# A change to a kernel

A Trainium2 kernel in raw Bass. Each change is traced through the code before it is run; then its result is given, and at the end why.

## The kernel

This version passes the check below. Parts that the changes do not touch are left out, as marked.

~~~python
from contextlib import ExitStack
import concourse.bass as bass
from concourse import mybir
F32 = mybir.dt.float32
F32R = mybir.dt.float32r
BF16 = mybir.dt.bfloat16
I32 = mybir.dt.int32
ALU = mybir.AluOpType
ACT = mybir.ActivationFunctionType
AX = mybir.AxisListType
ds = bass.ds
P = 128
LN_EPS = 1e-5
BIG = 1.0e30
def apart(eng, passed):
    eng.sem_inc(passed, 1)
class Tickets:
    def __init__(self, eng, sem, base=0):
        self.eng, self.sem, self.base, self.n = eng, sem, base, 0
    def done(self, ins):
        ins.then_inc(self.sem, 1)
        self.n += 1
        return self.n
    def need(self, ticket):
        self.eng.wait_ge(self.sem, self.base + ticket)
    def link(self, ins):
        self.need(self.done(ins))
def bass_two_layers(nc, x, W1, b1, W2, b2, W3, b3, Wr, Wg, Wu, Wd, WkT, WqT, WvT, WuT, kln_w, kln_b, qln_w, qln_b,
                    cent, ebias, Ws_up, Ws_down, W_up, W_down, out):
    B, L, D = x.shape
    T = B * L
    NT = T // P
# ... lines 33 to 38 left out
    SUB = 4
# ... lines 40 to 48 left out
    with ExitStack() as ctx:
        def sb(name, shape, dt):
            return ctx.enter_context(nc.sbuf_tensor(name, shape, dt))
# ... lines 52 to 54 left out
        bank = [ps[:, i, :] for i in range(8)]
        x_res = sb("x_res", [P, NT, D], F32)
        ident = sb("ident", [P, P], F32)
        eps_c = sb("eps_c", [P, 1], F32)
# ... lines 59 to 61 left out
        mv = sb("mv", [P, 2, SUB, 2], F32)
        lnv = sb("lnv", [P, 2, SUB], F32)
        rstd = sb("rstd", [P, 2, SUB], F32)
# ... lines 65 to 82 left out
        bias = sb1("bias", [P, 2, M1], F32)
# ... lines 84 to 106 left out
        base = sb1("base", [P, E1], F32)
# ... lines 108 to 139 left out
        E2, F2 = cent.shape[1], W_up.shape[2]
# ... lines 141 to 148 left out
        wst = sb("wst", [P, 2, WC], F32)
        shf = sb("shf", [P, F2 + D], F32)
        shh = sb("shh", [P, F2 + D], F32R)
        shl = sb("shl", [P, F2 + D], F32R)
        cen_s = sb("cen_s", [P, E2], F32)
        ebi = sb("ebi", [P, E2], F32)
        attn = ExitStack()
        def sb2(name, shape, dt):
            return attn.enter_context(nc.sbuf_tensor(name, shape, dt))
        H = 16
        S = D // H
        HW = 32
        KA, QA = 2, 2
        KS = 3 * S
# ... lines 163 to 176 stand in the diff
        crs = sb2("crs", [P, 2], F32)
        xc = sb2("xc", [P, 2, D], F32)
        xch = sb2("xch", [P, 2, P], F32R)
        xcl = sb2("xcl", [P, 2, P], F32R)
        zs = sb2("zs", [P, 2, 2, 3 * D], F32)
        ms = sb2("ms", [P, 2 * H], F32)
        csq = sb2("csq", [P, 2, 2 * D], F32)
        vsm = sb2("vsm", [P, 2, 2 * H], F32)
# ... lines 185 to 197 stand in the diff
        ot = sb2("ot", [P, 2, 4, 2 * P], F32)
        rc = sb2("rc", [P, 2, H], F32)
        oo = sb2("oo", [P, 2, D], F32)
        ooT = sb2("ooT", [P, 2, P], F32)
        attn.close()
# ... lines 203 to 209 stand in the diff
        bi = sb("bi", [P, SUB, E2], F32)
        m8 = sb("m8", [P, SUB, 8], F32)
        mr = sb("mr", [P, SUB, E2], F32)
        g4 = sb("g4", [P, 6, SUB, E2], F32)
# ... lines 214 to 219 stand in the diff
        hl4 = sb("hl4", [P, 3, TT], F32R)
        oT4 = sb("oT4", [P, TT], F32)
        y4 = sb("y4", [P, 2, SUB, D], F32)
        NU = NP2 + 1
        x_in = [sem(f"x_in{i}") for i in range(4)]
# ... lines 225 to 229 left out
        dve_passed, pool_passed = sem("dve_passed"), sem("pool_passed")
# ... lines 231 to 249 left out
        wd_done, sh_in, sh_done, d_const = (sem(n) for n in (
            "w2_parts", "shared_in", "shared_parts", "d_const"))
        act_d, dve_d = sem("act_d"), sem("dve_d")
        dve_s = sem("dve_s")
        d_mv, d_rs, d_xn, d_T, d_Tc, d_hl, d_af, d_afc, d_ex, d_cs, d_cT, d_cw = (sem(n) for n in (
            "ln4_stats", "ln4_rstd", "ln4_out", "ln4_T", "ln4_T_copied", "x4_parts", "r2_logits", "r2_copied", "r2_exp",
            "r2_weights", "r2_T", "r2_done"))
        u_up, u_cw, u_sg, u_h, u_hh, u_hl, u_dn, u_oT, u_y, u_T = (sem(n) for n in (
# ... lines 258 to 261 left out
        c_mv, c_rs, c_xn, c_xT, c_xh, c_xl, c_z, c_zs, c_cen, c_sq, c_vs, c_rq, c_n, c_wb, c_nh, c_lo, c_dup, c_vp = (
# ... lines 263 to 265 left out
        c_T, c_qT, c_kT, c_S1, c_mx, c_nm, c_T2, c_q2, c_S2, c_P, c_PV, c_OT, c_F1, c_F2, c_F3, c_F4, c_F5, c_F6 = (
# ... lines 267 to 270 left out
        QU = E1 * I1 // (NPIECE // 2 - 1)
        QC = E1 * JC // (NPIECE // 2 - 1)
# ... lines 273 to 277 left out
        DVE_S, DVE_D = 4, 19
# ... lines 279 to 289 left out
        def tiles_of(eng, tile):
            last = T // TT - 1
            tile(0, 0, None, True, True)
            tile(1, 1, (0, 0, 0), True, True)
            with eng.Fori(1, (last - 1) // 2) as it:
                tile(it * 2, 0, (it * 2 - 1, 1, it - 1), True, True)
# ... lines 296 to 301 stand in the diff
            if u % 2:
                eng.wait_ge(u_hlp, t * (NU // 2) + u // 2 + 1)
            else:
                eng.wait_ge(u_hl, t * (NU - NU // 2) + u // 2 + 1)
        def rows(h, n):
            return slice((h % 4) * HW, (h % 4) * HW + n)
# ... lines 308 to 311 left out
        def heads4(v, c):
            return v[:, :, c * D:(c + 1) * D].rearrange("p u (h s) -> p u h s", h=H)
        def over_both(w, c):
            return w[:, c, :, :].rearrange("p h s -> p (h s)").unsqueeze(1).broadcast_to([P, 2, D])
# ... lines 316 to 320 left out
        def _(sp_):
            for i in range(4):
                n = NT // 4
                sp_.dma_start(x_res[:, i * n:(i + 1) * n, :], x_tok[:, i * n:(i + 1) * n, :]).then_inc(x_in[i], 16)
            for o, src in ((0, W1), (D, W2), (D + N, W3)):
                sp_.dma_start(w123[:, o:o + src.shape[1]], src).then_inc(small_in, 16)
            for r in range(2):
                for o, src in ((0, b1), (D, b2), (D + N, b3)):
                    n = src.shape[0]
                    sp_.dma_start(bias[:, r, o:o + n],
                                  src.rearrange("(a n) -> a n", a=1).broadcast_to([P, n])).then_inc(small_in, 16)
# ... lines 332 to 338 left out
            def load_block(b, u):
                src = sp_.value_load(blk_src[0:1, ds(b, 1)], min_val=0, max_val=(E1 - 1) * REG + T)
                sp_.dma_start(xb[:, u, :], xs[ds(src, P), :]).then_inc(xb_in[u], 16)
            for u in range(4):
                sp_.sem_inc(ys_out[u], 16)
            def store_block(b, u):
                sp_.wait_ge(yb_r, b + 1)
                sp_.dma_start(ys[ds(b * P, P), :], yb[:, u, :]).then_inc(ys_out[u], 16)
            sp_.wait_ge(tails, 1)
            for e in range(E1):
                first_row = sp_.value_load(tail[0:1, e:e + 1], min_val=0, max_val=(E1 - 1) * REG + T)
                sp_.dma_start(xs[ds(first_row, P), :], zrow[:, :]).then_inc(tails_in, 16)
# ... lines 351 to 373 left out
            sp_.dma_start(wuT[:, :], WuT).then_inc(c_in, 16)
            for j, w in enumerate((qln_w, kln_w, qln_b, kln_b)):
                sp_.dma_start(ln8[:, j, :], w.rearrange("(a n) -> a n", a=1).broadcast_to([P, S])).then_inc(c_in, 16)
            sp_.dma_start(shf[:, 0:F2], Ws_up).then_inc(sh_in, 16)
            sp_.dma_start(shf[0:F2, F2:F2 + D], Ws_down).then_inc(sh_in, 16)
            sp_.dma_start(cen_s[:, :], cent).then_inc(sh_in, 16)
# ... lines 380 to 400 left out
        def _(pool):
# ... lines 402 to 414 left out
            own.done(pool.affine_select(out=ident[:, :], in_=ident[:, :], compare_op=ALU.not_equal, fill=1.0,
                                        base=0, pattern=[[-1, P]], channel_multiplier=1))
            own.done(pool.affine_select(out=trif[:, :], in_=trif[:, :], compare_op=ALU.is_gt, fill=0.0,
                                        base=0, pattern=[[1, P]], channel_multiplier=-1))
# ... lines 419 to 438 left out
            def gather(b, p):
# ... lines 440 to 442 left out
                pool.tensor_copy(gps[:, p, :], gpi[:, ds(b * (2 * K1), 2 * K1)]).then_inc(gps_r, 1)
# ... lines 444 to 459 left out
            own.done(pool.affine_select(out=identb[:, :], in_=identb[:, :], compare_op=ALU.not_equal, fill=1.0,
                                        base=0, pattern=[[-1, P]], channel_multiplier=1))
            own.done(pool.affine_select(out=mskf[:, 0, :], in_=mskf[:, 0, :], compare_op=ALU.is_ge, fill=-BIG,
                                        base=0, pattern=[[-1, P]], channel_multiplier=1))
            own.done(pool.affine_select(out=mskf[:, 1, :], in_=mskf[:, 1, :], compare_op=ALU.is_ge, fill=-BIG,
                                        base=0, pattern=[[1, P]], channel_multiplier=-1))
# ... lines 466 to 468 left out
            def p1_pool(b, p):
                pool.wait_ge(c_rq, b + 1)
                for n, c in ((1, 1), (2, 0)):
                    cols = slice(c * D, (c + 1) * D)
                    pool.tensor_tensor(heads4(nq[:, 0, :, :], c), heads4(zs[:, p, :, :], c),
                                       rq[:, :, c * H:(c + 1) * H].unsqueeze(3).broadcast_to([P, 2, H, S]),
                                       op=ALU.mult).then_inc(c_n, 1)
                    pool.wait_ge(c_n, b * 2 + n)
                    pool.tensor_tensor(nq[:, 1, :, cols], nq[:, 0, :, cols], over_both(lnw, c), op=ALU.mult).then_inc(pool_w, 1)
                    pool.wait_ge(pool_w, b * 2 + n)
                    pool.tensor_tensor(nq[:, 0, :, cols], nq[:, 1, :, cols], over_both(lnb, c), op=ALU.add).then_inc(c_wb, 1)
            def p1_low(b, p):
# ... lines 481 to 484 left out
                for n, dst, c, o in ((1, ks, 1, S), (2, qs, 0, 2 * S)):
                    pool.wait_ge(c_nh, b * 2 + n)
                    apart(pool, pool_passed)
                    pool.tensor_tensor(dst[:, p, :, :, o:o + S], heads4(nq[:, 0, :, :], c),
                                       dst[:, p, :, :, 0:S].bitcast(F32), op=ALU.subtract).then_inc(c_lo, 1)
            def p2_pool(b, p):
                if not isinstance(b, int) or b >= 2:
                    pool.wait_ge(c_PV, (b - 1) * 4)
                    apart(pool, pool_passed)
                pool.tensor_copy(vp[:, p, :, :, 0:S],
                                 zs[:, p, :, 2 * D:3 * D].rearrange("p u (h s) -> p u h s", h=H)).then_inc(c_vp, 1)
            def parts(c, p, loads):
                pool.wait_ge(w_in[p], loads)
                apart(pool, pool_passed)
                pool.tensor_copy(wh[:, ds(c * WC, WC)], wst[:, p, :]).then_inc(pool_h, 1)
                pool.wait_ge(pool_h, c + 1)
# ... lines 501 to 506 stand in the diff
                if A:
                    gather(i + 4, p)
                if isinstance(i, int) and i == -2:
                    for zeros in (qs[:, :, :, :, :], kz[:, 0, :, :, :], kz[:, 1, :, :, :]):
                        pool.memset(zeros.bitcast(F32), 0.0).then_inc(c_const, 1)
                if M:
                    p2_pool(i + 1, 1 - p)
                if E:
                    parts(i, p, (half + 1) * (16 * WC // D))
# ... lines 516 to 536 stand in the diff
                    apart(pool, pool_passed)
                    pool.tensor_tensor(hl4[:, u % 3, :], h4[:, u % 3, :], hh4[:, u % 3, :].bitcast(F32),
                                       op=ALU.subtract).then_inc(u_hlp, 1)
            tiles_of(pool, pool_tile)
        @block.scalar
        def _(act):
# ... lines 543 to 545 left out
            def rstd_of(own, bufs, ready, stats, n):
                m, l, r = bufs
                act.wait_ge(stats, n + 1)
                own.link(act.activation(l[:, :], m[:, :, 1], ACT.Ln, bias=eps_c[:, 0:1]))
                act.activation(r[:, :], l[:, :], ACT.Exp, scale=-0.5).then_inc(ready, 1)
            def copy_T(dst, first_bank, ready, made, n, s):
                act.wait_ge(made, 2 * n + s + 1)
                act.activation(dst[:, s, :, :].rearrange("p k d -> p (k d)"), bank[first_bank + s][:, :],
                               ACT.Copy).then_inc(ready, 1)
            def w_high(k, arrived, n, src, hi):
                act.wait_ge(arrived, 16 * n)
                act.activation(hi, src, ACT.Copy).then_inc(w_hi, 1)
            def act_round(k, one, two):
                own1, own2 = Tickets(act, act_own, k * ACT_1), Tickets(act, act_own2, (k - 1) * ACT_2)
                r = k - 1
                cols, chunks = slice(r * QU, r * QU + QU), slice(r * QC, r * QC + QC)
# ... lines 562 to 571 left out
                if one:
                    for s in range(2):
# ... lines 574 to 579 left out
                        act.activation(sp[:, s, 0, :, :], sp[:, s, 1, :, :], ACT.Ln, bias=1.0).then_inc(sp1, 1)
                    assert own1.n == ACT_1, own1.n
                if two:
                    act.wait_ge(df2, r + 1)
                    act.activation(r1[:, 4, :], r1[:, 3, :], ACT.Exp).then_inc(ex2, 1)
                    if r >= 2:
                        act.wait_ge(scat[r % 2], SCATTERED * (r // 2))
                    for s in range(2):
                        act.activation(xo[:, r % 2, s * SUB:(s + 1) * SUB, :], xm[:, s, :, :], ACT.Copy).then_inc(xo_r, 1)
# ... lines 589 to 594 left out
            def x_hi(b, v):
                act.wait_ge(xT_r, b + 1)
                act.activation(xbh[:, v, :], bank[0][:, 0:D], ACT.Copy).then_inc(xh_r, 1)
# ... lines 598 to 600 left out
            def h_hi(b, v):
                act.wait_ge(hT_r, b + 1)
                act.activation(hh[:, v, :], bank[2 + v][:, 0:IP], ACT.Copy).then_inc(hh_r, 1)
# ... lines 604 to 619 left out
                    silu(b, b % 2)
                h_hi(b - 1, (b - 1) % 2)
            act.wait_ge(c_in, 16 * 8)
            act.wait_ge(c_cen, 1)
# ... lines 624 to 629 stand in the diff
                b1, b2 = i + 1, i + 2
                def exp(g):
                    if E:
                        act.wait_ge(c_S2, i * 4 + g + 1)
                        if g >= 2 or not isinstance(i, int) or i > 0:
                            act.wait_ge(c_PV, i * 4 + g - 1)
                        act.activation(pt[:, g % 2, 0:2, :, :].rearrange("p b j k -> p (b j k)"),
                                       ps[:, 0:2, :].rearrange("p b k -> p (b k)"), ACT.Exp).then_inc(c_P, 1)
                        act.activation(pt[:, g % 2, 2, :, :].rearrange("p j k -> p (j k)"), bank[2], ACT.Exp).then_inc(c_P, 1)
                def out_copy(g):
                    if E:
                        act.wait_ge(c_PV, i * 4 + g + 1)
                        act.activation(ot[:, p, g, :], bank[6][:, 0:2 * P], ACT.Copy).then_inc(c_OT, 1)
                def q2_copy(b, c):
                    act.wait_ge(c_T2, 2 * b + c + 1)
                    act.activation(q2T[:, 2 * c:2 * c + 2, :].rearrange("p g t -> p (g t)"), bank[7], ACT.Copy).then_inc(
                        c_q2 if c else c_q2d, 1)
                def z_copy(u):
                    if P1:
                        act.wait_ge(c_z, 2 * b2 + u + 1)
                        act.activation(zs[:, p, u, :], bank[7][:, 0:3 * D], ACT.Copy).then_inc(c_zs, 1)
                def doubled(n, dst, c, again):
                    act.wait_ge(c_wb, b2 * 2 + n)
                    act.activation(dst[:, p, :, :, 0:S], heads4(nq[:, 0, :, :], c), ACT.Copy).then_inc(c_nh, 1)
                    act.activation(dst[:, p, :, :, again:again + S], heads4(nq[:, 0, :, :], c), ACT.Copy).then_inc(c_dup, 1)
# ... lines 655 to 658 left out
                if M:
                    act.wait_ge(c_T3, b1 + 1)
                    act.activation(kz[rows(0, KR), 1 - p, :, 0, :], two_banks(3, rows(0, KR)), ACT.Copy)
                if P1:
                    act.wait_ge(c_xT, b2 + 1)
                    act.activation(xch[:, :, :], bank[7][:, 0:2 * P].rearrange("p (u t) -> p u t", u=2),
                                   ACT.Copy).then_inc(c_xh, 1)
                if M:
                    for j in range(1, KA):
                        ins = act.activation(kz[rows(j, KR), 1 - p, :, j, :], two_banks(3, rows(j, KR)), ACT.Copy)
                    ins.then_inc(c_kz, 1)
# ... lines 670 to 675 stand in the diff
                    act.activation(cln[:, :], cmv[:, :, 1], ACT.Ln, bias=eps_c[:, 0:1]).then_inc(act_c, 1)
                    act.wait_ge(act_c, i + 4)
                    act.activation(crs[:, :], cln[:, :], ACT.Exp, scale=-0.5).then_inc(c_rs, 1)
                squares(0)
                exp(1)
                z_copy(1)
                squares(1)
                out_copy(0)
# ... lines 684 to 689 stand in the diff
                    act.wait_ge(act_c2, b2 + 1)
                    act.activation(rq[:, :, :], rql[:, :, :], ACT.Exp, scale=-0.5).then_inc(c_rq, 1)
                exp(2)
                out_copy(2)
                if isinstance(i, int) and i == -2:
                    act.wait_ge(c_const, 4)
                if P1:
                    doubled(1, ks, 1, 2 * S)
                if F:
                    act.wait_ge(c_F3, i)
                    act.activation(ooT[:, :, :], bank[7][:, 0:2 * P].rearrange("p (u t) -> p u t", u=2),
                                   ACT.Copy).then_inc(c_F4, 1)
                exp(3)
# ... lines 703 to 730 stand in the diff
                if u == 0:
                    if not (isinstance(t, int) and t == 0):
                        is_split(act, t, -3)
                    act.activation(h4[r, u % 3, :], bank[u % 3][r, :], ACT.Silu).then_inc(u_sg0, 1)
                else:
                    act.activation(sg4[r, u % 3, :], bank[u % 3][r, :], ACT.Silu).then_inc(u_sg, 1)
            def e_hi(t, u):
                r = slice(0, F2 if u == 0 else P)
# ... lines 739 to 746 left out
                act.activation(hh4[r, u % 3, :], h4[r, u % 3, :], ACT.Copy).then_inc(u_hh, 1)
            def out_copy4(t, p):
                act.wait_ge(u_dn, (t + 1) * NU)
                act.activation(oT4[:, :], bank[5 + 2 * p][:, :], ACT.Copy).then_inc(u_oT, 1)
# ... lines 751 to 772 left out
        def _(dve):
# ... lines 774 to 776 left out
            def stats(own, s, t0, ready):
                for k in range(SUB):
                    last = own.done(dve.bn_stats(out=st[:, s, k, :], in_=x_res[:, ds(t0 + k, 1), :]))
                own.need(last)
                apart(dve, dve_passed)
                for k in range(SUB):
                    ins = dve.bn_aggr(out=mv[:, s, k, :], in_=st[:, s, k, :])
                ins.then_inc(ready, 1)
# ... lines 785 to 802 left out
            def dve_round(k, one, two):
# ... lines 804 to 875 left out
                cols, chunks = slice((r - 1) * QU, r * QU), slice((r - 1) * QC, r * QC)
# ... lines 877 to 995 left out
            def x_lo(b, v):
                dve.wait_ge(xh_r, b + 1)
                dve.tensor_tensor(xbl[:, v, :], bank[0][:, 0:D], xbh[:, v, :].bitcast(F32),
                                  op=ALU.subtract).then_inc(xl_r, 1)
            def h_of(b, v):
                dve.wait_ge(sg_r, b + 1)
                dve.tensor_tensor(hb[:, v, 0:I1], sg[:, v, :], bank[6 + v][:, 0:I1], op=ALU.mult).then_inc(h_r, 1)
            def h_lo(b, v, first):
# ... lines 1004 to 1006 left out
                dve.tensor_tensor(hl[:, v, :], bank[2 + v][:, 0:IP], hh[:, v, :].bitcast(F32),
                                  op=ALU.subtract).then_inc(hl_r, 1)
            def y_out(b, u, again):
# ... lines 1010 to 1012 left out
                dve.tensor_reduce(yb[:, u, :], bank[1][:, 0:2 * D].rearrange("p (h d) -> p d h", h=2),
                                  axis=AX.X, op=ALU.add).then_inc(yb_r, 1)
# ... lines 1015 to 1037 left out
            def add_rows(b, p, loads):
                for u in range(2):
                    dve.wait_ge(yg_in[2 * p + u], loads)
                for c in range(K1):
                    for u in range(2):
# ... lines 1043 to 1045 left out
                        dve.scalar_tensor_tensor(x_res[:, t, :], yg[:, 2 * p + u, c:c + 1, :], wgt[:, t, c],
                                                 x_res[:, t, :], ALU.mult, ALU.add).then_inc(x2_half if c == 0 else x2_r, 1)
            for u in range(4):
                dve.wait_ge(ys_out[u], 16 * (NBLK // 4 + 1))
            dve.sem_inc(c_F6, 1)
            dve.memset(idr[:, 0, :].bitcast(F32), 0.0)
            dve.memset(idr[:, 2, :].bitcast(F32), 0.0).then_inc(c_w, 1)
            dve.wait_ge(c_in, 16 * 8)
            own = Tickets(dve, dve_c1)
            wqk = wqkv[:, 0:2 * D].rearrange("p (g s) -> p g s", s=S)
            own.link(dve.tensor_reduce(ms[:, :], wqk, axis=AX.X, op=ALU.add))
            dve.scalar_tensor_tensor(wqk, ms[:, :].unsqueeze(2).broadcast_to([P, 2 * H, S]), -1.0 / S, wqk,
                                     ALU.mult, ALU.add).then_inc(c_cen, 1)
            dve.wait_ge(c_w, 3)
            dve.tensor_tensor(wql[:, :], wqkv[:, :], wqh[:, :].bitcast(F32), op=ALU.subtract).then_inc(c_w, 1)
            scale = 1.0 / float(S) ** 0.5
            for j, (dst, c) in enumerate(((lnw, 0), (lnw, 1), (lnb, 0), (lnb, 1))):
                ins = dve.tensor_scalar(dst[:, c, :, :], ln8[:, j, :].unsqueeze(1).broadcast_to([P, H, S]),
# ... lines 1064 to 1069 stand in the diff
                    if F:
                        dve.wait_ge(c_F1, 2 * i - 1 + u)
                        o = bank[7][:, :].rearrange("p (h w) -> p h w", w=HW)
                        dve.reciprocal(rc[:, u, :], o[:, :, S]).then_inc(dve_cf, 1)
                        dve.wait_ge(dve_cf, 2 * i - 1 + u)
                        dve.tensor_tensor(oo[:, u, :].rearrange("p (h s) -> p h s", h=H), o[:, :, 0:S],
                                          rc[:, u, :].unsqueeze(2).broadcast_to([P, H, S]), op=ALU.mult).then_inc(c_F2, 1)
                def maxima(g):
                    if M:
                        dve.wait_ge(c_S1, b1 * 4 + g + 1)
                        for u, o in ((0, bank[3].rearrange("p (j k) -> p j k", j=4)),
                                     (1, ps[:, 4:6, :].rearrange("p b (j k) -> p (b j) k", j=2))):
                            ins = dve.tensor_reduce(nm[:, u, 4 * g:4 * g + 4], o, axis=AX.X, op=ALU.max, negate=True)
                        ins.then_inc(c_mx, 1)
                def place_maxima(c):
                    hs = slice(8 * c, 8 * c + 8)
                    dve.wait_ge(c_mx, b1 * 4 + 2 * c + 2)
                    dve.tensor_scalar(nmh[:, :, hs], nm[:, :, hs], 0.0, None, ALU.add).then_inc(dve_nm, 1)
                    dve.wait_ge(dve_nm, b1 * 2 + c + 1)
                    dve.tensor_copy(qs[:, 1 - p, :, hs, KS], nmh[:, :, hs].bitcast(F32))
                    dve.tensor_tensor(qs[:, 1 - p, :, hs, KS + 1], nm[:, :, hs], nmh[:, :, hs].bitcast(F32),
                                      op=ALU.subtract).then_inc(c_nm, 1)
# ... lines 1092 to 1100 left out
                if P1:
                    dve.wait_ge(c_xh, b2 + 1)
                    dve.tensor_tensor(xcl[:, :, :], bank[7][:, 0:2 * P].rearrange("p (u t) -> p u t", u=2),
                                      xch[:, :, :].bitcast(F32), op=ALU.subtract).then_inc(c_xl, 1)
# ... lines 1105 to 1122 left out
                if G:
                    dve.wait_ge(c_rs, b3 + 1)
                    for u in range(2):
                        ins = dve.tensor_scalar(xc[:, u:u + 1, :], x_res[:, ds(b3 * 2 + u, 1), :], cmv[:, u, 0:1],
                                                crs[:, u:u + 1], ALU.subtract, ALU.mult)
                    ins.then_inc(c_xn, 1)
                if P1:
                    dve.wait_ge(c_sq, b2 * 2 + 2)
                    dve.tensor_reduce(vsm[:, :, :], csq[:, :, :].rearrange("p u (g s) -> p u g s", s=S),
                                      axis=AX.X, op=ALU.add).then_inc(c_vs, 1)
# ... lines 1133 to 1141 stand in the diff
                if F:
                    dve.wait_ge(c_F5, i)
# ... lines 1144 to 1223 stand in the diff
                if u >= 3 or not (isinstance(t, int) and t == 0):
                    is_split(dve, t, u - 3)
                dve.tensor_tensor(h4[:, u % 3, :], sg4[:, u % 3, :], bank[3 + u % 2][:, :], op=ALU.mult).then_inc(u_h, 1)
            def e_lo(t, u):
                if u % 2:
                    return
                r = slice(0, F2 if u == 0 else P)
                dve.wait_ge(u_hh, t * NU + u + 1)
                dve.tensor_tensor(hl4[r, u % 3, :], h4[r, u % 3, :], hh4[r, u % 3, :].bitcast(F32),
                                  op=ALU.subtract).then_inc(u_hl, 1)
            def result(t, p, stored=0):
                dve.wait_ge(u_T, t + 1)
                if not isinstance(t, int) or t >= 2:
                    dve.wait_ge(o_out[p], stored * 16 + 16)
                dve.tensor_tensor(y4[:, p, :, :], bank[6][:, :].rearrange("p (k d) -> p k d", k=SUB),
                                  x_res[:, ds(t * SUB, SUB), :], op=ALU.add).then_inc(u_y, 1)
# ... lines 1240 to 1256 left out
        def _(pe):
# ... lines 1258 to 1305 left out
            def x_T(b, u, loads):
# ... lines 1307 to 1309 left out
                pe.transpose(bank[0][:, 0:P], xb[:, u, :], ident[:, :]).then_inc(xT_r, 1)
# ... lines 1311 to 1342 left out
            for b in range(NBLK + 2):
# ... lines 1344 to 1347 left out
                if b + 1 < NBLK:
                    expert[b + 1] = expert_of(b + 1)
                if 1 <= b <= NBLK:
                    h_T(b - 1, (b - 1) % 2)
                if b >= 2:
# ... lines 1353 to 1358 stand in the diff
                    for g in groups:
                        o = bank[first_bank + (g - groups[0]) // 2][:, (g % 2) * 2 * P:(g % 2 + 1) * 2 * P]
                        for u in range(2):
                            ins = pe.matmul(o, src[:, q, u, 4 * g:4 * g + 4, :].rearrange("p h w -> p (h w)"),
                                            idr[:, 1 - u:3 - u, :].rearrange("p a k -> p (a k)"),
                                            start=u == 0, stop=u == 1)
                    return ins
                def scores_k(g):
                    if E:
                        if g > 0 or not isinstance(i, int) or i > 0:
# ... lines 1369 to 1384 left out
                        ins.then_inc(c_S2, 1)
                def scores_q(g):
                    if M:
# ... lines 1388 to 1402 left out
                        ins.then_inc(c_S1, 1)
                def values(g):
                    if E:
                        pe.wait_ge(c_P, (i * 4 + g) * 2 + 1)
                        if g == 0:
                            pe.wait_ge(c_vp, i + 1)
# ... lines 1409 to 1424 left out
                def att_T(u):
                    if F:
# ... lines 1427 to 1430 left out
                        else:
                            pe.wait_ge(c_F6, i)
# ... lines 1433 to 1447 left out
                def with_maxima(q, b, c):
                    pe.wait_ge(c_nm, 2 * b + c + 1)
                    turned(qs, q, 7, (2 * c, 2 * c + 1)).then_inc(c_T2, 1)
# ... lines 1451 to 1459 left out
                if P1:
                    pe.wait_ge(c_xn, b2 + 1)
                    if not isinstance(i, int) or i > 0:
                        pe.wait_ge(c_F6, i)
# ... lines 1464 to 1470 left out
                if M:
# ... lines 1472 to 1475 left out
                    turned(qs, 1 - p, 5, range(4)).then_inc(c_T, 1)
# ... lines 1477 to 1483 left out
                if E:
                    if P1:
                        pe.wait_ge(c_zs, 2 * i + 6)
                    else:
                        pe.wait_ge(c_F6, i)
# ... lines 1489 to 1499 stand in the diff
                        ins = pe.transpose(bank[7][:, u * P:(u + 1) * P], oo[:, u, :], ident[:, :])
                    ins.then_inc(c_F3, 1)
                scores_q(3)
                if M:
# ... lines 1504 to 1511 left out
                if F:
                    if M:
                        wait_q2(pe, b1, 0)
                    pe.wait_ge(c_F4, i)
                    for u in range(2):
# ... lines 1517 to 1544 stand in the diff
                if u == 0:
                    pe.wait_ge(d_hl, t + 1)
                    pe.wait_ge(d_cw, t + 1)
                first = isinstance(t, int) and t == 0
# ... lines 1549 to 1554 left out
                if u == 0:
                    o, hi, lo = bank[0][0:F2, :], shh[:, 0:F2], shl[:, 0:F2]
                else:
                    c = slice((u - 1) * P, u * P)
# ... lines 1559 to 1561 left out
                pe.matmul(o, lo, xh4[:, p, :], start=False, stop=True).then_inc(u_up, 1)
                if u > 0:
# ... lines 1564 to 1567 left out
                    pe.matmul(bank[3 + u % 2][:, :], selr[:, 2 * u - 2:2 * u, :].rearrange("p e f -> p (e f)"), cwT[:, p, :], start=True, stop=True).then_inc(u_cw, 1)
# ... lines 1569 to 1582 left out
            def out_T(t):
                pe.wait_ge(u_oT, t + 1)
                if isinstance(t, int) and t == T // TT - 1:
                    pe.wait_ge(u_y, t)
# ... lines 1587 to 1634 left out
~~~

## The check

Each version is built for the chip and then run in the instruction-level simulator with its race detector on. The run must end, and the outputs must be finite and agree with the reference within bounds. A version can fail by a data race, a semaphore race, a deadlock, NaN or inf, wrong values, a read of memory that it has not written, or a refusal by the build. The simulator fills memory that was never written with NaN and refuses most reads of bytes that still belong to an earlier tile. The race detector takes semaphore waits and drains, with what follows from them, as order. Queue order serves between TensorE's matmuls and transposes, except in the row-tile case below; on another engine it does not order a compute instruction's write after an earlier compute instruction's read, whatever the distance. It also counts as data races, when nothing orders them, two engines on one PSUM bank and 32-partition quadrant, reads included; two matmuls from different row tiles of one tiling mode into one bank and quadrant; and two Pool instructions in which different Q7 cores both read or both write the same 16 partitions, the cores being counted from each operand's start partition. A wait on an engine's compute instruction covers its earlier compute instructions. Most reads of SBUF or PSUM bytes last written under another tensor's name are refused, padding included.

## Change 1, to the kernel above

~~~diff
--- before.py
+++ after.py
@@ -163,14 +163,9 @@
         wqkv = sb2("wqkv", [P, 3 * D], F32)
         wqh = sb2("wqh", [P, 3 * D], F32R)
         wql = sb2("wql", [P, 3 * D], F32R)
-        wuT = sb2("wuT", [P, D], F32)
         ln8 = sb2("ln8", [P, 4, S], F32)
         lnw = sb2("lnw", [P, 2, H, S], F32)
         lnb = sb2("lnb", [P, 2, H, S], F32)
-        identb = sb2("identb", [P, P], BF16)
-        idr = sb2("idr", [P, 3, P], F32R)
-        mskf = sb2("mskf", [P, 2, P], F32)
-        msk = sb2("msk", [P, 2, 4, P], BF16)
         cst = sb2("cst", [P, 2, 6], F32)
         cmv = sb2("cmv", [P, 2, 2], F32)
         cln = sb2("cln", [P, 2], F32)
@@ -185,13 +180,19 @@
         rql = sb2("rql", [P, 2, 2 * H], F32)
         rq = sb2("rq", [P, 2, 2 * H], F32)
         nq = sb2("nq", [P, 2, 2, 2 * D], F32)
-        qs = sb2("qs", [P, 2, 2, H, HW], F32R)
         ks = sb2("ks", [P, 2, 2, H, HW], F32R)
-        vp = sb2("vp", [P, 2, 2, H, S + 1], F32)
         qT = sb2("qT", [P, 4, 2 * P], F32R)
-        q2T = sb2("q2T", [P, 4, 2 * P], F32R)
         KR = KS + 2
         kz = sb2("kz", [P, 2, 4, 4, 2 * P], F32R)
+        wuT = sb2("wuT", [P, D], F32)
+        identb = sb2("identb", [P, P], BF16)
+        idr = sb2("idr", [P, 3, P], F32R)
+        mskf = sb2("mskf", [P, 2, P], F32)
+        msk = sb2("msk", [P, 2, 4, P], BF16)
+        qs = sb2("qs", [P, 2, 2, H, HW], F32R)
+        vp = sb2("vp", [P, 2, 2, H, S + 1], F32)
+        q2T = sb2("q2T", [P, 4, 2 * P], F32R)
+        id64 = sb2("id64", [P, E2], F32)
         nm = sb2("nm", [P, 2, H], F32)
         nmh = sb2("nmh", [P, 2, H], F32R)
         pt = sb2("pt", [P, 2, 3, 4, P], F32)
@@ -203,7 +204,6 @@
         xh4 = sb("xh4", [P, 2, TT], F32R)
         xl4 = sb("xl4", [P, 2, TT], F32R)
         cwT = sb("cwT", [P, 2, TT], F32R)
-        selr = sb("selr", [P, E2, F2], F32R)
         xnT4 = sb("xnT4", [P, SUB, P], F32)
         xm4 = sb("xm4", [P, SUB, D], F32)
         af = sb("af", [P, SUB, E2], F32)
@@ -214,6 +214,7 @@
         s4 = sb("s4", [P, 3, SUB], F32)
         cwh = sb("cwh", [P, SUB, E2], F32R)
         cs = sb("cs", [P, SUB, 2 * E2], F32)
+        selr = sb("selr", [P, E2, F2], F32R)
         sg4 = sb("sg4", [P, 3, TT], F32)
         h4 = sb("h4", [P, 3, TT], F32)
         hh4 = sb("hh4", [P, 3, TT], F32R)
@@ -296,6 +297,8 @@
                 tile(it * 2 + 1, 1, (it * 2, 0, it), True, True)
             tile(last - 1, 0, (last - 2, 1, last // 2 - 1), True, False)
             tile(last, 1, (last - 1, 0, last // 2), False, False)
+        def x4_bank(n):
+            return bank[3] if isinstance(n, int) and n == 0 else bank[6]
         def is_split(eng, t, u):
             if u < 0:
                 t, u = t - 1, NU + u
@@ -501,6 +504,21 @@
                 apart(pool, pool_passed)
                 pool.tensor_tensor(wl[:, ds(c * WC, WC)], wst[:, p, :], wh[:, ds(c * WC, WC)].bitcast(F32),
                                    op=ALU.subtract).then_inc(wd_done, 1)
+            def shared_parts():
+                pool.wait_ge(sh_in, 16 * 4)
+                for rows_, cols in ((slice(0, P), slice(0, F2)), (slice(0, F2), slice(F2, F2 + D))):
+                    pool.tensor_copy(shh[rows_, cols], shf[rows_, cols]).then_inc(sh_done, 1)
+                pool.wait_ge(sh_done, 2)
+                for rows_, cols in ((slice(0, P), slice(0, F2)), (slice(0, F2), slice(F2, F2 + D))):
+                    pool.tensor_tensor(shl[rows_, cols], shf[rows_, cols], shh[rows_, cols].bitcast(F32),
+                                       op=ALU.subtract).then_inc(sh_done, 1)
+            def expert_rows():
+                pool.tensor_tensor(id64[:, :], ident[:, 0:E2], ident[:, E2:2 * E2], op=ALU.add).then_inc(d_const, 1)
+                pool.wait_ge(c_S1, 4 * B)
+                pool.wait_ge(c_S2, 4 * (B - 1))
+                pool.wait_ge(d_const, 1)
+                apart(pool, pool_passed)
+                pool.tensor_copy(selr[:, :, :], id64[:, :].unsqueeze(2).broadcast_to([P, E2, F2])).then_inc(d_const, 1)
             def pool_turn(i, half, p, E, F, M, P1, G, A):
                 if isinstance(i, int) and i == -3:
                     return
@@ -516,21 +534,11 @@
                 if P1:
                     p1_pool(i + 2, p)
                     p1_low(i + 2, p)
+                if i == B - 2:
+                    shared_parts()
+                if i == B - 1:
+                    expert_rows()
             turns(pool_turn, pool)
-            pool.wait_ge(sh_in, 16 * 4)
-            for rows_, cols in ((slice(0, P), slice(0, F2)), (slice(0, F2), slice(F2, F2 + D))):
-                pool.tensor_copy(shh[rows_, cols], shf[rows_, cols]).then_inc(sh_done, 1)
-            pool.wait_ge(sh_done, 2)
-            for rows_, cols in ((slice(0, P), slice(0, F2)), (slice(0, F2), slice(F2, F2 + D))):
-                pool.tensor_tensor(shl[rows_, cols], shf[rows_, cols], shh[rows_, cols].bitcast(F32),
-                                   op=ALU.subtract).then_inc(sh_done, 1)
-            pool.wait_ge(c_F6, B + 1)
-            sel_f = selr[:, :, :].bitcast(F32)
-            pool.memset(sel_f, 0.0).then_inc(d_const, 1)
-            for k in range(2):
-                pool.wait_ge(d_const, k + 1)
-                pool.affine_select(out=selr[:, :, :], in_=sel_f, compare_op=ALU.not_equal, fill=1.0,
-                                   base=-k * E2, pattern=[[-1, E2], [0, F2]], channel_multiplier=1).then_inc(d_const, 1)
             def pool_tile(t, p, before, N, S):
                 for u in range(1, NU, 2):
                     pool.wait_ge(u_hh, t * NU + u + 1)
@@ -624,6 +632,20 @@
             act.activation(wqh[:, :], wqkv[:, :], ACT.Copy).then_inc(c_w, 1)
             act.activation(idr[:, 1, :], ident[:, :], ACT.Copy).then_inc(c_w, 1)
             act.wait_ge(c_w, 6)
+            def x4_rstd(n, p):
+                act.wait_ge(d_mv, n + 1)
+                act.activation(lnv[:, p, :], mv[:, p, :, 1], ACT.Ln, bias=eps_c[:, 0:1]).then_inc(act_d, 1)
+                act.wait_ge(act_d, n + 1)
+                act.activation(rstd[:, p, :], lnv[:, p, :], ACT.Exp, scale=-0.5).then_inc(d_rs, 1)
+            def x4_T(n, p):
+                act.wait_ge(d_T, n + 1)
+                act.activation(xnT4[:, :, :].rearrange("p k t -> p (k t)"), x4_bank(n)[:, :], ACT.Copy).then_inc(d_Tc, 1)
+            def x4_exp(n, p):
+                act.wait_ge(d_afc, n + 1)
+                act.activation(g4[:, 0, :, :], af[:, :, :], ACT.Exp, scale=-1.0).then_inc(d_ex, 1)
+            def x4_weights(n, p):
+                act.wait_ge(d_cT, n + 1)
+                act.activation(cwT[:, p, :], x4_bank(n)[:, :], ACT.Copy).then_inc(d_cw, 1)
             def act_turn(i, half, p, E, F, M, P1, G, A):
                 if i == -3:
                     act.preload_act_table_set(TABLE)
@@ -670,6 +692,9 @@
                     act.wait_ge(c_T, b1 + 1)
                     act.activation(qT[:, :, :], two_banks(5, rows(0, P)), ACT.Copy).then_inc(c_qT, 1)
                 exp(0)
+                if i == B - 1:
+                    for n in range(2):
+                        x4_rstd(n, n)
                 z_copy(0)
                 if G:
                     act.wait_ge(c_mv, i + 4)
@@ -684,6 +709,8 @@
                 if E:
                     q2_copy(i, 1)
                 out_copy(1)
+                if i == B - 1:
+                    x4_T(0, 0)
                 if P1:
                     act.wait_ge(c_vs, b2 + 1)
                     act.activation(rql[:, :, :], vsm[:, :, :], ACT.Ln, bias=eps_c[:, 0:1], scale=1.0 / S).then_inc(act_c2, 1)
@@ -703,28 +730,13 @@
                 if M:
                     q2_copy(b1, 0)
                 out_copy(3)
+                if i == B - 1:
+                    x4_exp(0, 0)
+                if i == B:
+                    x4_weights(0, 0)
                 if P1:
                     doubled(2, qs, 0, S)
             turns(act_turn, act)
-            def x4_rstd(n, p):
-                act.wait_ge(d_mv, n + 1)
-                act.activation(lnv[:, p, :], mv[:, p, :, 1], ACT.Ln, bias=eps_c[:, 0:1]).then_inc(act_d, 1)
-                act.wait_ge(act_d, n + 1)
-                act.activation(rstd[:, p, :], lnv[:, p, :], ACT.Exp, scale=-0.5).then_inc(d_rs, 1)
-            def x4_T(n, p):
-                act.wait_ge(d_T, n + 1)
-                act.activation(xnT4[:, :, :].rearrange("p k t -> p (k t)"), bank[6][:, :], ACT.Copy).then_inc(d_Tc, 1)
-            def x4_exp(n, p):
-                act.wait_ge(d_afc, n + 1)
-                act.activation(g4[:, 0, :, :], af[:, :, :], ACT.Exp, scale=-1.0).then_inc(d_ex, 1)
-            def x4_weights(n, p):
-                act.wait_ge(d_cT, n + 1)
-                act.activation(cwT[:, p, :], bank[6][:, :], ACT.Copy).then_inc(d_cw, 1)
-            for n in range(2):
-                x4_rstd(n, n)
-            x4_T(0, 0)
-            x4_exp(0, 0)
-            x4_weights(0, 0)
             def e_silu(t, u):
                 act.wait_ge(u_up, t * NU + u + 1)
                 r = slice(0, F2 if u == 0 else P)
@@ -1064,6 +1076,74 @@
                                         scale if c == 0 else 1.0, None, ALU.mult)
                 if j % 2:
                     ins.then_inc(c_w, 1)
+            def x4_stats(n, p):
+                own = Tickets(dve, dve_s, n * DVE_S)
+                stats(own, p, n * SUB, d_mv)
+                assert own.n == DVE_S
+            def flat(v):
+                return v.rearrange("p k e -> p (k e)")
+            def routing(n, p):
+                own = Tickets(dve, dve_d, n * DVE_D)
+                def norm():
+                    dve.wait_ge(d_rs, n + 1)
+                    for k in range(SUB):
+                        ins = dve.tensor_scalar(xm4[:, k:k + 1, :], x_res[:, ds(n * SUB + k, 1), :], mv[:, p, k, 0:1],
+                                                rstd[:, p, k:k + 1], ALU.subtract, ALU.mult)
+                    ins.then_inc(d_xn, 1)
+                def high():
+                    dve.wait_ge(d_Tc, n + 1)
+                    apart(dve, dve_passed)
+                    own.done(dve.tensor_copy(xh4[:, p, :], flat(xnT4[:, :, :])))
+                def low():
+                    own.need(1)
+                    dve.tensor_tensor(xl4[:, p, :], flat(xnT4[:, :, :]), xh4[:, p, :].bitcast(F32),
+                                      op=ALU.subtract).then_inc(d_hl, 1)
+                def affinity():
+                    dve.wait_ge(d_af, n + 1)
+                    dve.tensor_copy(af[:, :, :], x4_bank(n)[:, 0:SUB * E2].rearrange("p (k e) -> p k e", e=E2)).then_inc(d_afc, 1)
+                def biased():
+                    dve.wait_ge(d_afc, n + 1)
+                    own.done(dve.tensor_tensor(bi[:, :, :], af[:, :, :],
+                                               ebi[:, :].unsqueeze(1).broadcast_to([P, SUB, E2]), op=ALU.add))
+                def largest():
+                    own.need(own.n)
+                    apart(dve, dve_passed)
+                    for k in range(SUB):
+                        own.done(dve.max(out=m8[:, k, :], in_=bi[:, k, :]))
+                def replaced():
+                    own.need(own.n)
+                    apart(dve, dve_passed)
+                    for k in range(SUB):
+                        own.done(dve.match_replace(out=mr[:, k, :], in_to_replace=m8[:, k, :], in_values=bi[:, k, :],
+                                                   imm_value=-BIG))
+                def chosen():
+                    own.need(own.n)
+                    own.done(dve.tensor_tensor(g4[:, 1, :, :], mr[:, :, :], bi[:, :, :], op=ALU.not_equal))
+                def sigmoid():
+                    dve.wait_ge(d_ex, n + 1)
+                    own.done(dve.tensor_scalar(g4[:, 2, :, :], g4[:, 0, :, :], 1.0, None, ALU.add))
+                def then(op):
+                    def step():
+                        own.need(own.n)
+                        own.done(op())
+                    return step
+                def weights():
+                    own.need(own.n)
+                    apart(dve, dve_passed)
+                    dve.tensor_copy(cs[:, :, 0:E2], cwh[:, :, :].bitcast(F32))
+                    dve.tensor_tensor(cs[:, :, E2:2 * E2], g4[:, 5, :, :], cwh[:, :, :].bitcast(F32),
+                                      op=ALU.subtract).then_inc(d_cs, 1)
+                    assert own.n == DVE_D, own.n
+                return [norm, high, low, affinity, biased, largest, replaced, chosen, sigmoid,
+                        then(lambda: dve.reciprocal(g4[:, 3, :, :], g4[:, 2, :, :])),
+                        then(lambda: dve.tensor_tensor(g4[:, 4, :, :], g4[:, 3, :, :], g4[:, 1, :, :], op=ALU.mult)),
+                        then(lambda: dve.tensor_reduce(s4[:, 0, :], g4[:, 4, :, :], axis=AX.X, op=ALU.add)),
+                        then(lambda: dve.tensor_scalar(s4[:, 1, :], s4[:, 0, :], 1e-8, None, ALU.add)),
+                        then(lambda: dve.reciprocal(s4[:, 2, :], s4[:, 1, :])),
+                        then(lambda: dve.tensor_tensor(g4[:, 5, :, :], g4[:, 4, :, :],
+                                                       s4[:, 2, :].unsqueeze(2).broadcast_to([P, SUB, E2]), op=ALU.mult)),
+                        then(lambda: dve.tensor_scalar(cwh[:, :, :], g4[:, 5, :, :], 0.0, None, ALU.add)),
+                        weights]
             def dve_turn(i, half, p, E, F, M, P1, G, A):
                 b1, b2 = i + 1, i + 2
                 def attended(u):
@@ -1133,9 +1213,27 @@
                 maxima(1)
                 if M:
                     place_maxima(0)
+                if i == B - 1:
+                    for n in range(2):
+                        x4_stats(n, n)
+                    dve.wait_ge(c_vp, B)
+                    first_norm()
                 attended(0)
+                if i == B - 1:
+                    first_high()
+                    first_low()
+                    first_affinity()
+                    first_biased()
+                    first_largest()
+                if i == B:
+                    for step in first_weights:
+                        step()
                 maxima(2)
                 attended(1)
+                if i == B - 1:
+                    first_replaced()
+                    first_chosen()
+                    first_sigmoid()
                 maxima(3)
                 if M:
                     place_maxima(1)
@@ -1144,80 +1242,10 @@
                     t = ds((i - 1) * 2, 2)
                     dve.tensor_tensor(x_res[:, t, :], bank[7][:, 0:2 * D].rearrange("p (u d) -> p u d", u=2),
                                       x_res[:, t, :], op=ALU.add).then_inc(c_F6, 1)
+            (first_norm, first_high, first_low, first_affinity, first_biased, first_largest, first_replaced, first_chosen,
+             first_sigmoid, *first_weights) = routing(0, 0)
             turns(dve_turn, dve)
-            def x4_stats(n, p):
-                own = Tickets(dve, dve_s, n * DVE_S)
-                stats(own, p, n * SUB, d_mv)
-                assert own.n == DVE_S
-            def flat(v):
-                return v.rearrange("p k e -> p (k e)")
-            def routing(n, p):
-                own = Tickets(dve, dve_d, n * DVE_D)
-                def norm():
-                    dve.wait_ge(d_rs, n + 1)
-                    for k in range(SUB):
-                        ins = dve.tensor_scalar(xm4[:, k:k + 1, :], x_res[:, ds(n * SUB + k, 1), :], mv[:, p, k, 0:1],
-                                                rstd[:, p, k:k + 1], ALU.subtract, ALU.mult)
-                    ins.then_inc(d_xn, 1)
-                def high():
-                    dve.wait_ge(d_Tc, n + 1)
-                    apart(dve, dve_passed)
-                    own.done(dve.tensor_copy(xh4[:, p, :], flat(xnT4[:, :, :])))
-                def low():
-                    own.need(1)
-                    dve.tensor_tensor(xl4[:, p, :], flat(xnT4[:, :, :]), xh4[:, p, :].bitcast(F32),
-                                      op=ALU.subtract).then_inc(d_hl, 1)
-                def affinity():
-                    dve.wait_ge(d_af, n + 1)
-                    dve.tensor_copy(af[:, :, :], bank[6][:, 0:SUB * E2].rearrange("p (k e) -> p k e", e=E2)).then_inc(d_afc, 1)
-                def biased():
-                    dve.wait_ge(d_afc, n + 1)
-                    own.done(dve.tensor_tensor(bi[:, :, :], af[:, :, :],
-                                               ebi[:, :].unsqueeze(1).broadcast_to([P, SUB, E2]), op=ALU.add))
-                def largest():
-                    own.need(own.n)
-                    apart(dve, dve_passed)
-                    for k in range(SUB):
-                        own.done(dve.max(out=m8[:, k, :], in_=bi[:, k, :]))
-                def replaced():
-                    own.need(own.n)
-                    apart(dve, dve_passed)
-                    for k in range(SUB):
-                        own.done(dve.match_replace(out=mr[:, k, :], in_to_replace=m8[:, k, :], in_values=bi[:, k, :],
-                                                   imm_value=-BIG))
-                def chosen():
-                    own.need(own.n)
-                    own.done(dve.tensor_tensor(g4[:, 1, :, :], mr[:, :, :], bi[:, :, :], op=ALU.not_equal))
-                def sigmoid():
-                    dve.wait_ge(d_ex, n + 1)
-                    own.done(dve.tensor_scalar(g4[:, 2, :, :], g4[:, 0, :, :], 1.0, None, ALU.add))
-                def then(op):
-                    def step():
-                        own.need(own.n)
-                        own.done(op())
-                    return step
-                def weights():
-                    own.need(own.n)
-                    apart(dve, dve_passed)
-                    dve.tensor_copy(cs[:, :, 0:E2], cwh[:, :, :].bitcast(F32))
-                    dve.tensor_tensor(cs[:, :, E2:2 * E2], g4[:, 5, :, :], cwh[:, :, :].bitcast(F32),
-                                      op=ALU.subtract).then_inc(d_cs, 1)
-                    assert own.n == DVE_D, own.n
-                return [norm, high, low, affinity, biased, largest, replaced, chosen, sigmoid,
-                        then(lambda: dve.reciprocal(g4[:, 3, :, :], g4[:, 2, :, :])),
-                        then(lambda: dve.tensor_tensor(g4[:, 4, :, :], g4[:, 3, :, :], g4[:, 1, :, :], op=ALU.mult)),
-                        then(lambda: dve.tensor_reduce(s4[:, 0, :], g4[:, 4, :, :], axis=AX.X, op=ALU.add)),
-                        then(lambda: dve.tensor_scalar(s4[:, 1, :], s4[:, 0, :], 1e-8, None, ALU.add)),
-                        then(lambda: dve.reciprocal(s4[:, 2, :], s4[:, 1, :])),
-                        then(lambda: dve.tensor_tensor(g4[:, 5, :, :], g4[:, 4, :, :],
-                                                       s4[:, 2, :].unsqueeze(2).broadcast_to([P, SUB, E2]), op=ALU.mult)),
-                        then(lambda: dve.tensor_scalar(cwh[:, :, :], g4[:, 5, :, :], 0.0, None, ALU.add)),
-                        weights]
             STEP_AT = (10, 13, 14, 15, 16, 17, 18, 19, 20, 21, 22, 23, 24, 25, 26, 27, 28)
-            for n in range(2):
-                x4_stats(n, n)
-            for step in routing(0, 0):
-                step()
             def e_h(t, u):
                 dve.wait_ge(u_sg, t * NP2 + u)
                 dve.wait_ge(u_cw, t * NP2 + u)
@@ -1353,6 +1381,23 @@
                     down(b - 2, b % 2, expert.pop(b - 2))
             pe.wait_ge(c_in, 16 * 8)
             pe.wait_ge(c_w, 6)
+            def x4_turned(n, free):
+                pe.wait_ge(d_xn, n + 1)
+                if free is not None:
+                    pe.wait_ge(u_y, free)
+                for k in range(SUB):
+                    ins = pe.transpose(x4_bank(n)[:, k * P:(k + 1) * P], xm4[:, k, :], ident[:, :])
+                ins.then_inc(d_T, 1)
+            def x4_logits(n):
+                pe.wait_ge(d_Tc, n + 1)
+                for k in range(SUB):
+                    ins = pe.matmul(x4_bank(n)[:, k * E2:(k + 1) * E2], xnT4[:, k, :], cen_s[:, :], start=True, stop=True)
+                ins.then_inc(d_af, 1)
+            def x4_weights(n):
+                pe.wait_ge(d_cs, n + 1)
+                for k in range(SUB):
+                    ins = pe.transpose(x4_bank(n)[:, k * P:(k + 1) * P], cs[:, k, :], ident[:, :])
+                ins.then_inc(d_cT, 1)
             def pe_turn(i, half, p, E, F, M, P1, G, A):
                 b1, b2 = i + 1, i + 2
                 def turned(src, q, first_bank, groups):
@@ -1489,11 +1534,18 @@
                     with_maxima(p, i, 1)
                 values(1)
                 scores_k(2)
+                if i == B - 1:
+                    x4_turned(0, None)
                 att_T(0)
                 scores_q(2)
                 values(2)
+                if i == B:
+                    x4_weights(0)
                 att_T(1)
                 scores_k(3)
+                if i == B - 1:
+                    pe.wait_ge(sh_in, 16 * 4)
+                    x4_logits(0)
                 if F:
                     pe.wait_ge(c_F2, 2 * i)
                     for u in range(2):
@@ -1517,28 +1569,7 @@
                         ins = pe.matmul(bank[7][:, u * D:(u + 1) * D], ooT[:, u, :], wuT[:, :], start=True, stop=True)
                     ins.then_inc(c_F5, 1)
             turns(pe_turn, pe)
-            def x4_turned(n, free):
-                pe.wait_ge(d_xn, n + 1)
-                if free is not None:
-                    pe.wait_ge(u_y, free)
-                for k in range(SUB):
-                    ins = pe.transpose(bank[6][:, k * P:(k + 1) * P], xm4[:, k, :], ident[:, :])
-                ins.then_inc(d_T, 1)
-            def x4_logits(n):
-                pe.wait_ge(d_Tc, n + 1)
-                for k in range(SUB):
-                    ins = pe.matmul(bank[6][:, k * E2:(k + 1) * E2], xnT4[:, k, :], cen_s[:, :], start=True, stop=True)
-                ins.then_inc(d_af, 1)
-            def x4_weights(n):
-                pe.wait_ge(d_cs, n + 1)
-                for k in range(SUB):
-                    ins = pe.transpose(bank[6][:, k * P:(k + 1) * P], cs[:, k, :], ident[:, :])
-                ins.then_inc(d_cT, 1)
-            pe.wait_ge(sh_in, 16 * 4)
-            x4_turned(0, None)
-            x4_logits(0)
-            x4_weights(0)
-            pe.wait_ge(d_const, 3)
+            pe.wait_ge(d_const, 2)
             pe.wait_ge(sh_done, 4)
             pe.wait_ge(wd_done, NC)
             def e_up(t, p, u):
~~~

### Trace

1. Hunks in order.
 - SBUF list: wuT, identb, idr, mskf, msk, qs, vp and q2T move behind kz; id64 [P,E2] F32 is new. All belong to the `attn` stack.
 - Later list, allocated after `attn.close()`: selr moves from behind cwT to behind cs, so xnT4, xm4, af, bi, m8, mr, g4, s4, cwh and cs shift down.
 - `x4_bank(n)`: bank 3 for the integer 0, bank 6 otherwise.
 - Pool: `shared_parts` at i == B-2 and `expert_rows` at i == B-1, replacing the tail code. d_const now reaches 2, and the c_F6 wait is gone.
 - ACT: x4_rstd, x4_T, x4_exp at B-1; x4_weights at B.
 - DVE: stats and norm up to sigmoid at B-1; the remaining steps at B.
 - PE: x4_turned and x4_logits at B-1, x4_weights at B; the final wait is d_const 2.

2. Which turns are integer turns? `i == B - 1` must be met by a Python integer. The body of `turns` is left out. `p2_pool` tests `isinstance(b, int)`, so loops may exist, and the flags E, F, M, P1 must fall off at the end: P1 needs i+2 < B, M needs i+1 < B, and F at i = B handles pair B-1 (`t = ds((i - 1) * 2, 2)`). So B-2, B-1 and B have distinct flags and are integer turns. At B-1: E and F true, M and P1 false. At B: only F.

3. Bank 3 at turn B-1. Attention uses banks 3 to 5 for `scores_q` (M) and for turned k and q (M). With M false at B-1, the last use of bank 3 is at turn B-2. Its readers there are DVE's `maxima(g)` and the kz copies of ACT and DVE.
 Does `x4_turned(0)` write after those reads? It waits d_xn 1. norm on DVE follows maxima(3) of turn B-2 in DVE order, and a wait on an engine's compute instruction covers its earlier compute instructions. ACT's kz copies precede PE's scores_q in the same turn through c_kz, and rstd (d_rs) is later on ACT than those copies, with norm waiting on d_rs. Closed by `pe.wait_ge(d_xn, n + 1)`.

4. Is x_res final when its first tokens are used? Stats read subtiles n*SUB..+3 for n = 0, 1, thus tiles 0 to 7, which belong to pairs 0 to 3. DVE's attention add at turn i updates pair i-1, at the end of the turn. At B-1, before `attended(0)`, pairs through B-3 are done. Pairs 0..3 need B ≥ 6. T/TT tiles with `(last - 1) // 2` loops suggest many tiles; NT = 2B, and `last - 2` also suggests at least four tiles, thus NT ≥ 16 and B ≥ 8. The add and bn_stats are on the same DVE queue; is there an ordering wait? The adds increment c_F6. For B-3, PE waits on c_F6 (`pe.wait_ge(c_F6, i)`), and DVE waits on PE's later products. Pair 3 is at least two turns old when B ≥ 8, so the chain covers it.

5. mv, lnv, rstd and st: `mv` is a long-lived `sb`. stats' writes and reads pass through d_mv, d_rs. `dve_s` Tickets base 0 and 4; in `stats` the bn_aggr comes after need(4). Both n run before norm, as before.

6. Memory overlay, the chief suspicion: tensors after `attn.close()` reuse attn bytes. Those now written during turns B-1 and B must not lie on attn tensors still live: kz of pair B-1, wuT, identb, idr, msk, qs, vp, q2T, id64, pt, ot, rc, oo, ooT. The reorder puts wqkv..kz first, then the other live ones. Order of early tensors, per-partition bytes with D = 128 (xch is [P,2,P] for D; the transposes of xb use P): wqkv 1536, wqh 1536, wql 1536, ln8 4*8*4 = 128, lnw 1024, lnb 1024, cst 48, cmv 16, cln 8, crs 8, xc 1024, xch 1024, xcl 1024, zs 2*2*384*4 = 6144, ms 128, csq 2048, vsm 256, rql 256, rq 256, nq 4096, ks 2*2*16*32*4 = 8192, qT 4096, kz 2*4*4*256*4 = 32768. S = 8, from D/H.
 Cumulative: 4608 after wql; 6784 after lnb; 6864 after crs; 9936 after xcl; 16080 after zs; 16208 ms; 18256 csq; 19024 rq; 23120 nq; 31312 ks; 35408 qT; 68176 kz. Padding is not known but changes little.

7. New list, TT = SUB*P = 512: xh4 4096, xl4 4096, cwT 4096, xnT4 2048, xm4 2048, then af, bi, mr each 4*E2*4, g4 six times, and so on. E2 = 64 (id64 adds two halves of ident: E2 = P/2). af 1024, bi 1024, m8 128, mr 1024, g4 6144, s4 48, cwh 1024, cs 2048. Line 203's preceding hidden lines cannot hold more than a few tensors; the hunk context shows xh4 at line 203, directly after `attn.close()` at 202.
 Offsets: xh4 0–4096, xl4 –8192, cwT –12288, xnT4 –14336, xm4 –16384, af –17408, bi –18432, m8 –18560, mr –19584, g4 –25728, s4 –25776, cwh –26800, cs –28848, selr 28848 + 64*F2*4. With two experts' selr columns equal to 128 (`selr[:, 2u-2:2u, :]` gives P rows), F2 = 64, so selr is 16384 and ends at 45232. It lies on ks, qT and kz's first part, to 45232 of 35408..68176. TT = 512 agrees with bank width.

8. Who still uses those bytes?
 - xm4 (14336–16384) is on zs's end (9936–16080), ms, csq. zs[1] starts at 13008. The last zs reader is Pool `p2_pool(B-1)` at turn B-2, V columns. DVE's norm waits `dve.wait_ge(c_vp, B)`: closed, deliberately. csq's squares end earlier on ACT; DVE's own read of them increments c_vs, which comes back to DVE through ACT's c_rq and Pool's c_vp.
 - xnT4 (12288–14336) by ACT: also zs; ACT waits d_T, after d_xn, after c_vp. Closed.
 - xh4/xl4 over wqkv..xcl: last users are PE's z products for pair B-1 (turn B-3), Pool's lnw/lnb reads then, and DVE; d_Tc follows. G finishes at B-4. cwT at turn B covers xcl and zs: closed.
 - af, bi, m8, mr over csq/vsm/rql/rq and the start of nq: Pool's reads of rq were before c_n; Pool order before c_vp; ACT's reads of nq were before d_rs. Closed.
 - g4 (19584–25728) over nq and ks's beginning; cwh, cs inside ks. ACT writes g4[0] (19584–20608) on nq, last read by ACT `doubled` and Pool p1_low at turn B-3. DVE writes g4[1..]: 20608–22656 for chosen and sigmoid: nq. Turn B: g4[3..5], cwh, cs up to 28848 over ks. ks was last read by PE's `turned(ks…)` of pair B-1 in turn B-2. Closed by d_af.
 - selr over ks, qT, kz. kz is read by scores_k and scores_q, and is double-buffered: kz[p] is 16384 bytes per half: kz[0] 35408–51792, kz[1] 51792–68176. selr ends at 45232, inside kz[0]. At turn B-1 scores_k (E) reads kz[p]; p of B-1. With B even, B-1 is odd and p = 1, so kz[1] is live, kz[0] free. Pair b's kz is written with `1 - p` during i = b-1, so parity holds.

9. selr's waits: `c_S1 4*B` says all scores_q are done, covering kz[0]/qT reads there; `c_S2 4*(B-1)` covers scores_k through pair B-2, which used kz[0]. kz[1] untouched. But do scores_q read kz[1-p], for pair B-1, kz[1]? Irrelevant. ACT writes of kz[0] zones: pair B-2, before c_S1. Pool memset of kz[0] is Pool's own and waited for through c_const. Closed by the two waits, if B is even; pairs of 128-tokens with T/TT tiles give B = 2*(T/TT), even.

10. id64 placement: new attn tensor behind q2T, written by Pool before use. `ident[:, 0:E2] + ident[:, E2:2*E2]` yields 1 where partition mod 64 equals e, the same pattern as the two affine_selects. selr output is F32R from an F32 broadcast: a rounding copy, legal. Pool d_const wait 1 then copy; PE waits 2. Does d_const serve any other? Only that.
 Does anything after `attn.close()` overlay id64 while live? After selr: sg4 6144, h4, hh4, hl4 6144 each, oT4 2048, y4: these reach 45232+24576+2048+4096 = 75952, past 68176 onto wuT (512), identb (256), idr (1536), mskf, msk, qs… They are written after turns. sg4/h4/hh4 end at 63664, hl4 at 69808 on wuT, identb, idr. ACT's first h4 comes after PE's u_up, in PE order after all turns, so PE's reads of kz, wuT, idr are covered. oT4 and y4 overlay mskf, msk and qs, later in the chain. Closed.

11. The tool's rule on bytes last written under another name: any attn tensor read after overlay? wuT, rc, oo, ooT, and pt are above. cst/cmv/crs end at 6864 under xh4, G over. Safe. lnw, lnb likewise.

12. ACT order. x4_rstd at B-1 waits d_mv, after DVE's position before attended(0). DVE earlier in that turn: maxima none; no wait on exp(1). But norm waits d_rs from ACT after exp(0): available. x4_T waits d_T: PE x4_turned comes after values(1), scores_k(2). values(1) needs exp(1), before x4_T; scores_k(2) needs exp(1) to have freed its banks: before. out_copy(1) precedes x4_T. Fine. x4_turned waits d_xn needing c_vp B, from turn B-2. DVE first_high waits d_Tc; ACT x4_T after out_copy(1): fine. DVE affinity waits d_af: PE x4_logits after att_T(1), scores_k(3). att_T(1) in PE produces c_F1, whose consumer `attended(1)` on DVE follows affinity. att_T(1) shares bank 7 with attended(0): done before on DVE. scores_k(3) needs exp(2) on ACT, which follows x4_T: fine; values(2) needs exp(2). sh_in comes by DMA. x4_logits waits d_Tc. PE then `c_F2 2*i`, needing attended(1), after affinity: fine. ACT between: out_copy(2), then `c_F3` wait, after PE's F3, after d_af: no loop. x4_exp is after out_copy(3), waiting d_afc: fine. DVE first_sigmoid waits d_ex, after attended(1), before `dve.wait_ge(c_F5, i)`. ACT: out_copy(3) needs c_PV for group 3; PE values(3) sits in hidden lines, perhaps after the c_F5 product. PE needs c_F4 from ACT, which precedes exp(3). No PE wait on c_F6 of this turn is printed within this turn. No cycle.

13. Turn B: DVE first_weights after attended(0), waiting nothing but itself; PE x4_weights waits d_cs before att_T(1). attended(0) needs att_T(0), earlier on PE. Then ACT x4_weights after c_F3, no cycle. Bank 3 in turn B: affinity's read precedes d_cs. For n = 0 the af read in bank 3 follows d_af. Logits overwrite bank 3 after ACT's copy: d_Tc wait. E is false in B, so E's banks 0 to 2 and bank 6 are not involved.

14. Pool: `shared_parts` at B-2 waits sh_in 64. SP's shf loads are after c_in loads, before turn-related stores; the buffers shf, shh and shl are persistent. d_const and `apart` are balanced: dve_passed and pool_passed increments are not seen waited. Pool does not block p2_pool(B-1): M precedes in the turn, so c_vp B is unaffected. In expert_rows, c_S1 4*B is reached at B-2. Later pool turn B has nothing needed.

15. DVE bias read: `ebi` in biased was previously covered by a PE wait on sh_in 64 followed by d_af. Now the sh_in wait stands before x4_logits, so biased after d_af is covered. cen_s too. Space: only id64 adds 256 bytes within attn; small.

16. Weighing. Overlay is the riskiest place: xm4 on zs, closed by `dve.wait_ge(c_vp, B)`, and selr on kz[0], closed by `pool.wait_ge(c_S2, 4 * (B - 1))`. Attention's hidden use of bank 3 and B's size remain unprinted. No certain fault was found; a data race from a hidden line is the leading alternative. The forecast is a pass.

Verdict before the run: it passes the check (chance of passing: 77 in 100).

### Result

The version passed the check.

## Why change 1 passed

A near version failed with a data race:

~~~text
RaceCondition: Single-core race (core 0)
WRITE(xm4) without proper synchronization with prior op READ(zs) which is Pool instruction #362, but this WRITE is only synchronized with Pool instructions through #361.
Prior Instruction I-1549 :  PL TensorCopy out=[dt.float32@vp_set+288:[[576, 128], [9, 32], [1, 8]]] in=[dt.float32@zs_set+1024:[[1536, 128], [384, 2], [1, 128]]]  update:S[v_spread]++1
[cut]
~~~

From that version to this one:

~~~diff
--- before.py
+++ after.py
@@ -1217,4 +1217,5 @@
                     for n in range(2):
                         x4_stats(n, n)
+                    dve.wait_ge(c_vp, B)
                     first_norm()
                 attended(0)
~~~

The weakest place is `norm`, which now runs in turn B-1 and writes `xm4`. By the printed shapes (neglecting padding) `xm4` takes bytes 14336 to 16384 of each partition, and `zs` takes 9936 to 16080. `zs` still holds V for pair B-1 until Pool's `p2_pool(B-1)` in turn B-2 has copied it into `vp`.

The near version differs only by `dve.wait_ge(c_vp, B)`. Its message names exactly this pair: WRITE(xm4) against READ(zs), Pool instruction #362, with DVE ordered only through #361. The source offset 1024 is 768 + 256, slot 1's V columns. Those bytes start at 14032 and 15568 for the two sub-tiles, 512 each, so both meet `xm4`. The message's `v_spread` is likely the semaphore behind `c_vp`.

`p2_pool` increments `c_vp` once per pair, so the value B means that the last copy has finished. The rule comes from the check and the message: a write needs a wait that covers the earlier read by another engine, directly or through a chain of waits. The later write of `xnT4` over `zs` follows through `d_xn` and `d_T`. In the kernel before the change `norm` stood after `turns`, and by the same count `xm4` took bytes 30720 to 32768, on `qs` and off `zs` (15312 to 21456). The new order of the two lists put it on `zs`.

On a chip. No chip run of this version is shown, and a pass in the simulator leaves that open.

The trace in hindsight. The forecast was right. Step 8 decided it: it put `xm4` on the end of `zs` and closed this with the wait on `c_vp`, the very line that the near version lacks. Some details in it are wrong, and none carries the verdict. Step 3 leaves out bank 6: `turned(qs, 1 - p, 5, range(4))` fills banks 5 and 6. In step 8 `xl4` ends at 8192, inside `xch`, and does not reach `xcl`. In step 11 `cst` to `crs` (6784 to 6864) lie under `xl4`, not `xh4`. The byte sums recount to 68176 after `kz`, 45232 after `selr` and 75952 after `y4`.

Steps 2, 9 and 12 rested partly on left-out lines: the body of `turns`, the score matmuls and the last `values`. The pass settles, for the simulator, the doubts about bank 3, the size of B and the order of the turns. The message's `vp_set+288` confirms slot 1 for the copy that it names.

To carry over. When work moves earlier into a phase whose buffers its own buffers overlay, lay out both lists in bytes and, for each early write, find the wait that covers the last reader of those bytes on every engine, the writer's own included.
